# A change to a kernel

A Trainium2 kernel in Tile. Each change is traced through the code before it is run; then its result is given, and at the end why.

## The inputs

From the reference program:

~~~python
kernel_name = 'mk_adaln_d1_jaxref_r4_e2a5cf'
~~~

The reference program's inputs, by name, type and shape:

~~~text
L0_attn_hidden_states: float32 [4, 1024, 256]
L0_attn_Wq: float32 [1024, 256]
L0_attn_Wk: float32 [1024, 256]
L0_attn_Wv: float32 [1024, 256]
L0_attn_Wa: float32 [16, 256]
L0_attn_ba: float32 [16]
L0_attn_Wb: float32 [16, 256]
L0_attn_bb: float32 [16]
L0_attn_conv_q_w: float32 [1024, 1, 4]
L0_attn_conv_q_b: float32 [1024]
L0_attn_conv_k_w: float32 [1024, 1, 4]
L0_attn_conv_k_b: float32 [1024]
L0_attn_conv_v_w: float32 [1024, 1, 4]
L0_attn_conv_v_b: float32 [1024]
L0_attn_Wg: float32 [1024, 256]
L0_attn_bg: float32 [1024]
L0_attn_Wo: float32 [256, 1024]
L0_ffn_router_w: float32 [8, 256]
L0_ffn_w1: float32 [8, 512, 256]
L0_ffn_b1: float32 [8, 512]
L0_ffn_w2: float32 [8, 256, 512]
L0_ffn_b2: float32 [8, 256]
L0_c: float32 [4, 256]
L0_wmod: float32 [256, 1536]
~~~

## The kernel

This version passes the check below. Parts that the changes do not touch are left out, as marked.

~~~python
from contextlib import ExitStack
import concourse.bass as bass
import concourse.tile as tile
from concourse import mybir
from concourse._compat import with_exitstack
F32 = mybir.dt.float32
I32 = mybir.dt.int32
U32 = mybir.dt.uint32
AF = mybir.ActivationFunctionType
ALU = mybir.AluOpType
AX = mybir.AxisListType
PSUM = bass.MemoryType.PSUM
B, D, C, NH, DH, KC = 4, 256, 1024, 16, 64, 4
HP = NH // 2
TC, TH, TE = 32, 16, 8
TP = 2 * TC
BL = 256
NE, NF = 8, 512
P = 128
RW = D + 8
TOK, DIF, FIRST, WHO = D, D + 1, D + 2, D + 4
CLIP = 5.0
SAFE = 4.99
SILU_MIN = -0.28
DOUBTS = 32
# ... lines 26 to 32 stand in the diff
    ("ident", P), ("iota8", NE), ("mask", HP * DH), ("sel", TH * P), ("zw", P + TH - 1), ("bones", 2),
):
    _C[_name] = (_at, _at + _w)
    _at += _w
C_COLS = _at
C_SHORT = P + NE
def apart(tc, later, earlier):
    tc.declare_no_dep(later.ins, earlier.ins, reason="rows of different tokens or places")
def behind(tc, later, *earlier):
    for one in earlier:
        tc.add_manual_dep(
            later.ins,
            one.ins.name,
            mybir.DependencyInfo(mybir.DependencyClass.Sync, mybir.DependencyReason.DATA),
            reason="rows written there",
        )
# ... lines 49 to 53 left out
def modulation(tc, a, modt, run, modc=None):
# ... lines 55 to 58 left out
    with tc.tile_pool(name="m_sb", bufs=1) as mp, tc.tile_pool(
# ... lines 60 to 111 left out
def layernorm(nc, modt, eps):
    def norm_mod(pool, x, shift, scale, name, eng=None):
# ... lines 114 to 116 left out
        mv = pool.tile([P, 2], F32, name=f"{name}_mv")
        nc.vector.bn_aggr(mv, st)
        rs = pool.tile([P, 1], F32, name=f"{name}_rs")
# ... lines 120 to 128 left out
def adaln_block(ctx: ExitStack, tc: tile.TileContext, a: dict, out: bass.AP):
    nc = tc.nc
    nch = a["x"].shape[0]
    x1_dram = nc.dram_tensor("x1_scratch", [nch, P, D], F32, kind="Internal").ap()
# ... lines 133 to 145 left out
    rt = Routes(nc, cst, nch, con, ones, modt)
    chunks(tc, a, nch, con, ones, modt, modc, x1_dram, rt, out)
    blocks(tc, a, nch, con, modt, rt, out)
    with tc.tile_pool(name="n_ps", bufs=1, space=PSUM) as pp:
        ps = pp.tile([1, 1], F32, name="ps_ok")
        nc.tensor.matmul(ps, lhsT=rt.ok[:, 0:1], rhs=ones[:, 0:1], start=True, stop=True)
# ... lines 152 to 156 left out
class Routes:
    def __init__(self, nc, pool, nch, con, ones, modt):
        self.room = nch * P + BL
        dram = lambda name, shape: nc.dram_tensor(name, shape, F32, kind="Internal").ap()
        self.rows = dram("rows_scratch", [NE * self.room + BL, RW])
        self.gates = dram("gates_scratch", [B, D])
        self.nb = 2 * nch * P // BL + NE - 1
        self.next = pool.tile([P, NE], F32, name="next")
        nc.vector.tensor_scalar(self.next, con["iota8"], float(self.room), None, ALU.mult)
        self.before = pool.tile([P, P], F32, name="before")
        nc.vector.tensor_tensor_scan(self.before, ones, con["ident"], 0.0, ALU.mult, ALU.add)
        nc.vector.tensor_tensor(self.before, self.before, con["ident"], ALU.subtract)
        self.zero = pool.tile([P, RW], F32, name="zero_row")
# ... lines 170 to 172 left out
        self.tok, at, self.mark, self.line = toks[:, 0:1], toks[:, 1:2], toks[0:1, 2:3], toks[:, 3:4]
# ... lines 174 to 186 left out
        self.of = pool.tile([P, self.nb], F32, name="of_all")
        self.pad = pool.tile([P, 2, self.nb], F32, name="pad_all")
        self.ok = pool.tile([P, 2], F32, name="ok")
        self.nc, self.pool, self.nch, self.iota8 = nc, pool, nch, con["iota8"]
        self.sent = []
# ... lines 192 to 197 left out
    def plan(self, room):
        nc, pool, nch, iota8 = self.nc, self.pool, self.nch, self.iota8
        NB = self.nb
        NJ = nch * P // BL
        OVER = 1.0 / BL
        at = 0
# ... lines 204 to 232 left out
        of = self.of
# ... lines 234 to 243 left out
        nc.vector.scalar_tensor_tensor(off, off, float(BL), base, op0=ALU.mult, op1=ALU.add)
# ... lines 245 to 252 left out
        row = small("row", NB)
        nc.vector.tensor_reduce(row, pick, AX.X, ALU.add)
        nc.vector.scalar_tensor_tensor(row, iota, float(BL), row, op0=ALU.mult, op1=ALU.add)
# ... lines 256 to 266 left out
    def pads(self):
        nc, of, iota8, pick, NB = self.nc, self.of, self.iota8, self.pick, self.nb
        nch, small = self.nch, self.small
        some = small("some", 2, NE)
        nc.vector.tensor_scalar(some, self.free, 0.0, float(-nch * P), ALU.max, ALU.add)
        for s in range(2):
            nc.vector.tensor_tensor(
                pick,
                of.unsqueeze(2).to_broadcast([P, NB, NE]),
                iota8.unsqueeze(1).to_broadcast([P, NB, NE]),
                ALU.is_equal,
            )
            nc.vector.tensor_tensor(
                pick, pick, some[:, s].unsqueeze(1).to_broadcast([P, NB, NE]), ALU.mult
# ... lines 281 to 283 left out
def chunks(ctx, tc, a, nch, con, ones, modt, modc, x1_dram, rt, out):
    nc = tc.nc
    GA, SB, CB = 0, 1, 2
    ident, iota8 = con["ident"], con["iota8"]
    npair = nch // 2
    wp = ctx.enter_context(tc.tile_pool(name="c_w", bufs=1))
    bp = ctx.enter_context(tc.tile_pool(name="c_buf", bufs=1))
# ... lines 291 to 299 stand in the diff
    def take(pool, shape, name, tag=None, bufs=1, **more):
        tag = tag or name
        assert is_open.get(tag, 0) < bufs, tag
        is_open[tag] = is_open.get(tag, 0) + 1
        if bufs > 1:
            more["bufs"] = bufs
        return pool.tile(shape, F32, name=name, tag=tag, **more)
    def close(*tags):
        for tag in tags:
            is_open[tag] -= 1
            assert is_open[tag] >= 0, tag
    def need(*what):
        assert done.issuperset(what), what
    banks = [0]
    def bank(shape, name):
        banks[0] += 1
        return ps_g.tile(shape, F32, name=name, tag="g")
    half_p = lambda p: slice(p * 64, p * 64 + 64)
    quads = [slice(b * 32, b * 32 + 32) for b in range(B)]
# ... lines 319 to 324 left out
    conv = weight("conv", (P, 3, HP, KC + 1), nc.sync)
# ... lines 326 to 328 left out
    for p in range(2):
        for x in range(2):
            nc.scalar.dma_start(
                w_o[half_p(p)].rearrange("q (h x) d -> q x h d", x=2)[:, x],
                a["w_o"][half_p(x), :, p],
            )
        nc.sync.dma_start(b_gt[half_p(p)], a["b_g"][0, p].rearrange("(h i) -> i h", i=DH))
    bias = wp.tile([1, 2, 2, 2, HP], F32, name="bias")
    for par in range(2):
# ... lines 338 to 343 stand in the diff
    nc.gpsimd.memset(eye, 0.0)
    nc.gpsimd.memset(eye[:, 0 :: TC + 1], 1.0)
    diag = lambda z: z.rearrange("p t s -> p (t s)")[:, 0 : TC * TC : TC + 1]
    zero = bp.tile([P, TC], F32, name="zero")
    nc.gpsimd.memset(zero, 0.0)
    root = bp.tile([P, TC], F32, name="root")
    nc.gpsimd.memset(root, -0.5)
    T_all = bp.tile([P, 4, TE * (TC + 1)], F32, name="T")
    nc.gpsimd.memset(T_all, 0.0)
    T = T_all.rearrange("p x y -> p (x y)")[:, : TC * TC].rearrange("p (s t) -> p s t", t=TC)
    T_blocks = T_all[:, :, : TE * TC].rearrange("p x (s t) -> p x s t", t=TC)
    T_diag = T_all.rearrange("p x y -> p (x y)")[:, : TC * TC : TC + 1]
    hT = [bp.tile([P, 2, 2, B, KC - 1 + TC], F32, name=f"hT{i}") for i in range(2)]
    nc.gpsimd.memset(hT[0][:, :, 0, :, : KC - 1], 0.0)
    def statistics(rows):
        n = len(rows)
        mv = take(s1, [P, n, 2], "mv", padded_shape=[P, 8, 2])
        for i, x in enumerate(rows):
            st = s1.tile([P, 6], F32, name="st")
            nc.vector.bn_stats(st, x)
# ... lines 364 to 373 stand in the diff
        if name == "ln2_h":
            h = rt.h[turn[0] % 2]
            turn[0] += 1
        else:
            h = take(s2, [P, D], name, bufs=2)
        nc.scalar.activation(h[:, :D], x, AF.Identity, scale=stat[0], bias=stat[1])
# ... lines 380 to 384 left out
    def routing(chunks, hs):
        for (c, _), line in zip(chunks, hs):
            h = line[:, :D]
            ps = bank([P, 2, P], "ps_h2")
# ... lines 389 to 411 left out
            one = take(s1, [P, 2, NE], "one")
            nc.vector.tensor_tensor(
                one,
                iota8.unsqueeze(1).to_broadcast([P, 2, NE]),
                idf.unsqueeze(2).to_broadcast([P, 2, NE]),
# ... lines 417 to 419 left out
            nc.vector.tensor_tensor(both, one[:, 0], one[:, 1], ALU.add)
# ... lines 421 to 426 left out
            nc.gpsimd.tensor_tensor(free, free, left, ALU.add)
            yield
            ps = bank([P, 2, NE], "ps_rk")
# ... lines 430 to 443 stand in the diff
            nc.vector.tensor_copy(at, to)
            yield
            for k in range(2):
                one = nc.gpsimd.indirect_dma_start(
                    out=rt.rows,
                    out_offset=bass.IndirectOffsetOnAxis(ap=at[:, k : k + 1], axis=0),
                    in_=line,
                    in_offset=None,
# ... lines 452 to 457 stand in the diff
                nc.gpsimd.memset(rt.mark, 0.0)
            yield
    x_of = {}
    def load_x(c):
        x_of[c] = take(s3, [P, D], "x", bufs=9)
        for there, here in by_batch(a["x"][c], x_of[c]):
            nc.sync.dma_start(here, there)
    def load_kq(hp):
        w = s3.tile([P, 2, 2, P], F32, name="w_kq")
        for x, i in ((KK, 0), (QC, 1)):
# ... lines 468 to 476 stand in the diff
    w_next, v_next = [], []
    by_p = lambda z: z.rearrange("q (p x h) t -> q p x h t", p=2, x=2)
    def project(w, h_t, x, hp, o):
        ps = bank([P, 2 * B, KC - 1 + TC], "ps_q")
        for dc in range(2):
            nc.tensor.matmul(
                ps.rearrange("p y t -> p (y t)"),
                lhsT=w[:, dc],
                rhs=h_t[:, dc].rearrange("p x b t -> p (x b t)"),
                start=(dc == 0),
                stop=(dc == 1),
# ... lines 488 to 499 stand in the diff
    def idle(n):
        for _ in range(n):
            yield
    class Pair:
        def __init__(self, g, x, newer, after):
            self.g, self.x, self.newer, self.after = g, x, newer, after
            self.h_t = hT[g % 2]
        def rows(self):
            xs, after = self.newer or [], self.after
            rows = xs + [x for _, x in after]
            self.old = []
            if rows:
                stat = statistics(rows)
# ... lines 513 to 521 left out
            hs = [normed(x, stat(i), "ln1_h") for i, x in enumerate(xs)]
# ... lines 523 to 535 left out
        def decays(self):
            h_t = self.h_t
            need(("h", self.g))
            ps = bank([P, 2, 2, 2, HP], "ps_ab")
            nc.tensor.matmul(
# ... lines 541 to 545 left out
                skip_group_check=True,
            )
            for par in range(2):
                for dc in range(2):
                    for b, q in enumerate(quads):
                        nc.tensor.matmul(
# ... lines 552 to 556 left out
                            skip_group_check=True,
# ... lines 558 to 584 left out
            self.a_t = take(s2, [P, 2, TC], "a_t", bufs=3)
# ... lines 586 to 591 left out
            done.add(("dec", self.g))
            yield
        def keys_and_queries(self):
            need(("h", self.g), ("halo", self.g))
            kq = self.kq = take(s2, [P, 2, HP, 2, B, TC], "kq", bufs=2)
# ... lines 597 to 605 stand in the diff
                        if i and hp == HP - 1:
                            done.add(("kq", self.g))
                        yield
        def values(self):
            need(("h", self.g), ("halo", self.g))
            self.v = []
# ... lines 612 to 622 stand in the diff
                        ps,
                        lhsT=wg[:, dc],
                        rhs=self.h_t[:, dc, :, :, KC - 1 :].rearrange("p x b t -> p (x b) t"),
# ... lines 626 to 628 left out
                nc.scalar.activation(
                    gate[:, hp].rearrange("p x b t -> p (x b t)"),
                    ps.rearrange("p y t -> p (y t)"),
                    AF.Silu,
                    bias=b_gt[:, hp : hp + 1],
# ... lines 634 to 642 stand in the diff
            kend = self.kend = []
            kmax = take(s1, [P, 32], "kmax")
            for par in range(2):
                kend.append(take(s3, [P, HP, 2, DH], "kend", bufs=3))
                for x in range(2):
                    need(("kq", self.g))
                    hs = slice(4 * x, 4 * x + 4)
                    ps = bank([P, 4, 2, DH], "ps_kt")
                    for i in range(4):
                        nc.tensor.transpose(
                            ps[:, i].rearrange("q p j -> q (p j)"),
                            self.kq[:, 0, 4 * x + i, par].rearrange("q b t -> q (b t)"),
                            ident,
                        )
                    pick = lambda z: z.rearrange("q (p x h) -> q x h p", p=2, x=2)[:, par, hs]
# ... lines 658 to 677 left out
        def triangle(self):
            g, kq, dec, gam = self.g, self.kq, self.dec, self.gam
            need(("kq", g), ("dec", g))
            kk_r = self.kk_r = take(s1, [P, 32, TC], "kk_r")
            dq = self.dq = take(s2, [P, 32, TC], "dq", bufs=2)
# ... lines 683 to 757 left out
            for x in range(2):
                at = [slice(x * TH + y * TE, x * TH + (y + 1) * TE) for y in range(2)]
# ... lines 760 to 786 left out
            Tt = self.Tt = take(s2, [P, 32, TC], "Tt", bufs=2)
# ... lines 788 to 802 left out
        def scaled(self):
            g, kq = self.g, self.kq
# ... lines 805 to 812 left out
            for w in (1, 0):
                for par in range(2):
# ... lines 815 to 824 left out
                    if w == 1:
                        last = take(s3, [P, B, HP], "last", bufs=3)
                        nc.gpsimd.tensor_copy(last.rearrange("q b h -> q h b"), sc[:, :, :, TC - 1])
                        self.last.append(last)
                    close(("kk", "kk_r")[par])
                    if (w, par) == (0, 1):
                        done.add(("scaled", g))
                    yield
        def below(self):
            need(("Tr", self.g))
            kd, Tn, Tr, Tt = self.kd, self.Tn, self.Tr, self.Tt
            ps = bank([P, 32, TH], "ps_t1")
            at = banks[0]
            for n in range(32):
                for q in quads:
# ... lines 840 to 846 stand in the diff
            yield
            ps = bank([P, 32, TH], "ps_t2")
            at = banks[0]
            for n in range(32):
                for q in quads:
                    nc.tensor.matmul(
                        ps[q.start : q.start + TH, n],
                        lhsT=low[q, n],
                        rhs=Tr[q, n],
                        start=True,
                        stop=True,
# ... lines 858 to 864 stand in the diff
                nc.scalar.copy(Tt[top, :, TH:], ps[top])
            done.add(("T", self.g))
            yield
# ... lines 868 to 872 left out
    def in_halves(o, z):
        for x in range(2):
            nc.gpsimd.tensor_copy(
                o[:, x].rearrange("q (h p y) -> q h p y", p=2, y=2),
                z.rearrange("q (p x h) -> q x h p", p=2, x=2)[:, x]
                .unsqueeze(3).to_broadcast([P, HP, 2, 2]),
            )
    def to_channels(g, hs):
        h_t = hT[g % 2]
        if g > 0:
            nc.gpsimd.tensor_copy(h_t[:, :, 0, :, : KC - 1], hT[1 - g % 2][:, :, 1, :, TC:])
        ps = bank([P, 2, 2, B, TC], "ps_h")
        for par, h in enumerate(hs):
# ... lines 886 to 890 left out
        for dc in range(2):
            for b in range(B):
                nc.scalar.activation(
                    h_t[:, dc, :, b, KC - 1 :],
                    ps[:, dc, :, b],
                    AF.Identity,
                    scale=modc[:, dc, 1, b : b + 1],
                    bias=modc[:, dc, 0, b : b + 1],
                )
        done.add(("h", g))
    def halo(g):
        h_t = hT[g % 2]
        nc.gpsimd.tensor_copy(h_t[:, :, 1, :, : KC - 1], h_t[:, :, 0, :, TC:])
        done.add(("halo", g))
# ... lines 905 to 993 stand in the diff
                                rhs=u[q, hp, p],
# ... lines 995 to 1074 stand in the diff
            yield
            nc.gpsimd.tensor_tensor(x1, x1, add, ALU.add)
            close("Tr")
            nc.sync.dma_start(x1_dram[c], x1)
            finished.append((c, x1))
            yield
            nc.sync.dma_start(
# ... lines 1082 to 1089 stand in the diff
                apply_absolute_value=True,
            )
            for b, q in enumerate(quads):
                nc.sync.dma_start(
                    rt.u_dram[b][:, c * TC : (c + 1) * TC].rearrange("n t i -> t n i"),
                    u[q].rearrange("q h p (y i) -> q (h p y) i", y=2),
                )
            close("u")
            yield
            grow = take(s1, [P, 2, 32], "grow")
            nc.vector.tensor_tensor(
                grow,
                most.rearrange("q n z -> q z n"),
                self.pair.k_twice[:, par].unsqueeze(1).to_broadcast([P, 2, 32]),
                ALU.mult,
            )
            close("most")
            grow_t = take(s1, [P, 2, TC], "grow_t")
            nc.vector.transpose(
                grow_t.rearrange("q z t -> q (z t)"), grow.rearrange("q z n -> q (z n)")
            )
            close("grow")
            yield
            for z in range(2):
                at = c * TC
                nc.vector.tensor_tensor_scan(
                    rt.peak[:, z, at + 1 : at + 1 + TC], self.pair.a_t[:, par], grow_t[:, z],
                    rt.peak[:, z, at : at + 1], ALU.mult, ALU.add,
                )
            close("grow_t")
            if par == 1:
                close("a_t", "k_twice")
# ... lines 1122 to 1131 stand in the diff
            if name in streams:
                next(streams[name], None)
        for left in streams.values():
            for _ in left:
                pass
    def preparing(pair):
        return dict(
            n=pair.rows(),
            r=pair.routes(),
            d=pair.decays(),
            k=pair.keys_and_queries(),
            v=pair.values(),
            t=pair.triangle(),
            h=pair.rows_of_k(),
            s=pair.scaled(),
        )
    def sent(chunks, last):
        while True:
            if chunks:
                stat = statistics([x for _, x in chunks])
                yield
                hs = [normed(x, stat(i), "ln2_h") for i, (_, x) in enumerate(chunks)]
                close("rs", "nm")
                yield
                for h in hs:
                    modulated(h)
                yield
                yield from routing(chunks, hs)
                if chunks[-1][0] == last:
                    return
            while not finished:
                yield
            chunks = [finished.pop(0)]
    def loads(first):
        for c in range(first, min(first + 2, nch)):
            load_x(c)
            yield
# ... lines 1169 to 1181 stand in the diff
    )
# ... lines 1183 to 1189 stand in the diff
    close("rs", "nm")
    to_channels(0, hs)
    halo(0)
    newer = [x_of.pop(2 + par) for par in range(2)] if npair > 1 else None
    now = Pair(0, now_x, newer, [])
# ... lines 1195 to 1203 stand in the diff
            newer = [x_of.pop(2 * g + 4 + par) for par in range(2)] if g + 2 < npair else None
            now = Pair(g + 1, x, newer, after)
            streams.update(preparing(now))
            work(streams, PLAN)
        else:
            sending = sent(after, nch - 2)
            for i, name in enumerate(name for name in PLAN if name in streams):
                next(streams[name], None)
                if i % 2:
                    next(sending, None)
# ... lines 1214 to 1220 stand in the diff
    room = take(s2, [P, NH * 2 * TC * B], "plan", tag="kq", bufs=2)
    rt.plan(room)
    for _ in bounds:
        pass
    rt.pads()
    close("kq")
    ok = rt.ok
    ext = s1.tile([P, 2], F32, name="ext")
    nul = S.rearrange("p b h i -> p (b h i)")
    nc.scalar.activation(nul, nul, AF.Identity, scale=0.0, accum_out=ext[:, 1:2])
# ... lines 1231 to 1235 left out
def steps(ctx, tc, a, nch, ones, eps, x1_dram):
    nc = tc.nc
    SA, CA, GA = 0, 1, 2
    wp = ctx.enter_context(tc.tile_pool(name="a_w", bufs=1))
# ... lines 1240 to 1242 left out
    ident, mask, bones, zw = con["ident"], con["mask"], con["bones"], con["zw"]
# ... lines 1244 to 1247 left out
    bp = ctx.enter_context(tc.tile_pool(name="a_buf", bufs=1))
    sp = ctx.enter_context(tc.tile_pool(name="a_tmp", bufs=1))
# ... lines 1250 to 1252 left out
    ps_y = ctx.enter_context(tc.tile_pool(name="a_psy", bufs=1, space=PSUM))
    ps_k = ctx.enter_context(tc.tile_pool(name="a_psk", bufs=1, space=PSUM))
    ps_m = ctx.enter_context(tc.tile_pool(name="a_psm", bufs=2, space=PSUM))
# ... lines 1256 to 1270 left out
    S = [bp.tile([P, HP, DH], F32, name=f"S{b}") for b in range(B)]
    aS = [bp.tile([P, HP, DH], F32, name=f"aS{b}") for b in range(B)]
    ext = bp.tile([P, 3, HP, B, KC - 1 + TC], F32, name="ext")
    kq = [bp.tile([P, TH + half, P], F32, name=f"kq{half}") for half in range(2)]
# ... lines 1275 to 1284 left out
    def pre(i):
# ... lines 1286 to 1296 left out
        ps_s = ps_m.tile([P, 2 * NH], F32, name="ps_s", tag="m")
        nc.tensor.matmul(ps_s, lhsT=ones, rhs=b_ab, start=True, stop=False)
# ... lines 1299 to 1315 left out
        for hp in range(HP):
# ... lines 1317 to 1327 left out
            for w in range(3):
                taps = conv[:, w, hp]
# ... lines 1330 to 1353 left out
        for hp in range(HP):
# ... lines 1355 to 1365 left out
        ps_t = ps_m.tile([NH, 3, P], F32, name="ps_t", tag="m")
# ... lines 1367 to 1372 left out
        for hp in range(HP):
# ... lines 1374 to 1422 left out
        ps_g = ps_k.tile([P, HP * DH], F32, name="ps_g", tag="k")
# ... lines 1424 to 1438 left out
        ps_c = ps_k.tile([P, HP // 2, 2, 64], F32, name="ps_c", tag="k")
# ... lines 1440 to 1445 left out
        ps_o = ps_m.tile([P, D], F32, name="ps_o", tag="m")
# ... lines 1447 to 1455 left out
        x1 = sp.tile([P, D], F32, name="x1")
# ... lines 1457 to 1537 left out
class Doubts:
    def __init__(self, nc, pool, psum, nch, rt):
        self.nc, self.pool, self.psum, self.nch, self.rt = nc, pool, psum, nch, rt
    def parts(self):
        nc, nch, rt, peak = self.nc, self.nch, self.rt, self.rt.peak
        ok = rt.ok[:, 0:1]
        K = DOUBTS
# ... lines 1545 to 1548 left out
        reduce, both = nc.vector.tensor_reduce, nc.vector.tensor_tensor
# ... lines 1550 to 1556 left out
        rank = new(P, nch)
# ... lines 1558 to 1560 left out
        ps = self.psum.tile([P, D], F32, name="ps_yb")
# ... lines 1562 to 1592 left out
        part = new(P, K, nch)
# ... lines 1594 to 1606 left out
        ps = self.psum.tile([P, D], F32, name="ps_yb")
# ... lines 1608 to 1613 left out
        at = new(K, 2, dtype=U32)
# ... lines 1615 to 1633 left out
        yield from (None for _ in range(3))
# ... lines 1635 to 1671 left out
def blocks(ctx, tc, a, nch, con, modt, rt, out):
    nc = tc.nc
    GB = 3
    ident = con["ident"]
    NS = BL // P
    NB, table = rt.nb, rt.table
    kp = ctx.enter_context(tc.tile_pool(name="b_keep", side="right", bufs=1))
    sp = ctx.enter_context(tc.tile_pool(name="b_sb", side="right", bufs=2))
    wp = ctx.enter_context(tc.tile_pool(name="b_w", side="right", bufs=4))
    ps_t = ctx.enter_context(tc.tile_pool(name="b_pst", bufs=2, space=PSUM))
    ps_h = ctx.enter_context(tc.tile_pool(name="b_psh", bufs=4, space=PSUM))
    ps_y = ctx.enter_context(tc.tile_pool(name="b_psy", bufs=2, space=PSUM))
# ... lines 1684 to 1689 left out
    ctx.enter_context(tc.manual_schedule(engines={E.SP, E.PE, E.DVE, E.Activation}))
# ... lines 1691 to 1710 left out
            self.b2 = wp.tile([P, D], F32, name="b2")
# ... lines 1712 to 1715 left out
            ps = ps_t.tile([P, 2, NS, P], F32, name="ps_t")
# ... lines 1717 to 1748 left out
            self.gate = sp.tile([P, NS, D], F32, name="gate")
# ... lines 1750 to 1790 left out
    for one in todo[:3]:
# ... lines 1792 to 1798 left out
    for i, one in enumerate(todo):
# ... lines 1800 to 1807 left out
        now = []
# ... lines 1809 to 1818 left out
    for _ in checks:
        pass
@with_exitstack
def experts(ctx, tc, a, nch, con, norm_mod, modt, x1_dram, out):
    nc = tc.nc
    SB, CB, GB = 1, 2, 3
    ident, iota8 = con["ident"], con["iota8"]
    nsub = min(4, nch)
    wp = ctx.enter_context(tc.tile_pool(name="e_w", bufs=1))
    sp = ctx.enter_context(tc.tile_pool(name="e_sb", bufs=2))
    ps_h = ctx.enter_context(tc.tile_pool(name="e_psh", bufs=3, space=PSUM))
    ps_y = ctx.enter_context(tc.tile_pool(name="e_psy", bufs=3, space=PSUM))
    ps_m = ctx.enter_context(tc.tile_pool(name="e_psm", bufs=2, space=PSUM))
# ... lines 1832 to 1835 left out
    b2 = wp.tile([NE, D], F32, name="b2")
# ... lines 1837 to 1839 left out
        w1.append(wp.tile([P, 2, NF], F32, name=f"w1_{e}"))
        nc.scalar.dma_start(w1[e], a["w1"][e])
        w2.append(wp.tile([P, 4, D], F32, name=f"w2_{e}"))
        nc.scalar.dma_start(w2[e], a["w2"][e])
    for g in range(nch // nsub):
        x1 = sp.tile([P, nsub, D], F32, name="x1e", bufs=3)
# ... lines 1846 to 1873 left out
            one = sp.tile([P, 2, NE], F32, name="one")
# ... lines 1875 to 1947 left out
    nch = x.shape[1] // TC
# ... lines 1949 to 1991 left out
    nch = arrays["x"].shape[0]
# ... lines 1993 to 1998 left out
~~~

## The check

Each version is built for the chip and then run in the instruction-level simulator with its race detector on. The run must end, and the outputs must be finite and agree with the reference within bounds. A version can fail by a data race, a semaphore race, a deadlock, NaN or inf, wrong values, a read of memory that it has not written, or a refusal by the build. The simulator fills memory that was never written with NaN and refuses most reads of bytes that still belong to an earlier tile. Tile gives a tile its slot at its first write; tiles of one tag take their slots in the order in which the code first writes them, while other ready work may be reordered; a deadlock over slots is found when the kernel is built.

## Change 1, to the kernel above

~~~diff
--- before.py
+++ after.py
@@ -26,7 +26,7 @@
 LN_EPS = 1e-5
 NORM_EPS = 1e-12
 GATE_MIN = 0.25
-PLAN = "dkkllbdkllckcnkkllkdllckccnvcvbcbvcvcdkckcdncvccckkbrcckckckknvcrrckcccvkkxkcckckvrkckcttchtttrxtrrhcttrccvccrvthccchvsvhttbctsctccthcttctvtcvctnsccvvvccsrcrnttccsssvtcctsvscbtcrcv"
+PLAN = "llllllllllbbbffffccccccccccceeeeeeeeeeeffffbbbccccccccccceeeeeeeeeeennnnnnnnrrrrrrrrrrrrrrddddddddkkkkkkkkkkkkkkkkkkkkkkkkkkkkkkkkkkvvvvvvvvvvvvvvvvvvvvvvvvvvtttttttttttttttttttttttttttttthhhhhhhhssssssssssssxxxzzzzzzz"
 _C = {}
 _at = 0
 for _name, _w in (
@@ -291,9 +291,9 @@
     s1 = ctx.enter_context(tc.tile_pool(name="c_one", bufs=1))
     s2 = ctx.enter_context(tc.tile_pool(name="c_two", bufs=2))
     s3 = ctx.enter_context(tc.tile_pool(name="c_thr", bufs=3))
-    ps_c = ctx.enter_context(tc.tile_pool(name="c_psc", bufs=3, space=PSUM))
+    ps_c = ctx.enter_context(tc.tile_pool(name="c_psc", bufs=1, space=PSUM))
     ps_s = ctx.enter_context(tc.tile_pool(name="c_pss", bufs=1, space=PSUM))
-    ps_g = ctx.enter_context(tc.tile_pool(name="c_psg", bufs=3, space=PSUM))
+    ps_g = ctx.enter_context(tc.tile_pool(name="c_psg", bufs=4, space=PSUM))
     E = mybir.EngineType
     ctx.enter_context(tc.manual_schedule(engines={E.PE, E.DVE, E.Activation, E.Pool}))
     is_open, done = {}, set()
@@ -338,6 +338,7 @@
         for s in range(2):
             nc.vector.tensor_copy(bias[:, s, :, par], b_ab[:, s])
     QC, KK, VC = 0, 1, 2
+    AS = 1
     S = bp.tile([P, B, HP, DH], F32, name="S")
     nc.gpsimd.memset(S, 0.0)
     eye = bp.tile([P, TH * (TC + 1) + 1], F32, name="eye")
@@ -364,10 +365,11 @@
             nc.vector.bn_aggr(mv[:, i], st)
         rs = take(s1, [P, n], "rs", padded_shape=[P, 8])
         nc.vector.tensor_scalar_add(rs, mv[:, :, 1], LN_EPS)
+        nm = take(s1, [P, n], "nm", padded_shape=[P, 8])
+        nc.vector.tensor_scalar(nm, mv[:, :, 0], -1.0, None, ALU.mult)
+        close("mv")
         nc.gpsimd.tensor_tensor(rs, rs, root[:, :n], ALU.pow)
-        nm = take(s1, [P, n], "nm", padded_shape=[P, 8])
-        nc.vector.scalar_tensor_tensor(nm, mv[:, :, 0], -1.0, rs, op0=ALU.mult, op1=ALU.mult)
-        close("mv")
+        nc.gpsimd.tensor_tensor(nm, nm, rs, ALU.mult)
         return lambda i: (rs[:, i : i + 1], nm[:, i : i + 1])
     turn = [0]
     def normed(x, stat, name):
@@ -430,14 +432,14 @@
             nc.tensor.matmul(ps[:, 0], lhsT=rt.before, rhs=both, start=True, stop=True)
             nc.tensor.matmul(ps[:, 1], lhsT=ones, rhs=both, start=True, stop=True)
             close("both")
-            rank = take(s1, [P, 2, NE], "rank")
-            nc.scalar.copy(rank, ps)
-            yield
-            row = s1.tile([P, NE], F32, name="row")
-            nc.vector.tensor_tensor(row, rank[:, 0], rt.next, ALU.add)
-            nc.vector.tensor_tensor(rt.next, rank[:, 1], rt.next, ALU.add)
-            close("rank")
-            nc.vector.tensor_tensor(one, one, row.unsqueeze(1).to_broadcast([P, 2, NE]), ALU.mult)
+            held = banks[0]
+            yield
+            assert banks[0] < held + 4
+            nc.vector.tensor_tensor(ps[:, 0], ps[:, 0], rt.next, ALU.add)
+            nc.vector.tensor_tensor(
+                one, one, ps[:, 0].unsqueeze(1).to_broadcast([P, 2, NE]), ALU.mult
+            )
+            nc.vector.tensor_tensor(rt.next, ps[:, 1], rt.next, ALU.add)
             nc.vector.tensor_reduce(to, one, AX.X, ALU.add)
             close("one")
             at = s2.tile([P, 2], U32, name="at")
@@ -452,6 +454,10 @@
                 )
                 for other in rt.sent:
                     apart(tc, one, other)
+                assert sum(n <= c for n, _ in blanks) == (c + 1) * NE
+                for n, other in blanks:
+                    if n > c:
+                        apart(tc, one, other)
                 if len(rt.sent) == 4:
                     behind(tc, one, rt.sent.pop(0))
                 rt.sent.append(one)
@@ -468,9 +474,9 @@
             nc.sync.dma_start(w[:, :, i], a["w_qkv"][:, :, x, hp])
         return w
     def load_v(hp):
-        w = s3.tile([P, 2, P], F32, name="w_v", bufs=2)
+        w = s3.tile([P, 2, P], F32, name="w_v", bufs=3)
         nc.sync.dma_start(w, a["w_qkv"][:, :, VC, hp])
-        wg = s3.tile([P, 2, P], F32, name="w_gt", bufs=2)
+        wg = s3.tile([P, 2, P], F32, name="w_gt", bufs=4)
         for p in range(2):
             nc.sync.dma_start(wg[:, :, half_p(p)], a["w_g"][:, :, p, hp * DH : (hp + 1) * DH])
         return w, wg
@@ -488,12 +494,16 @@
             )
         taps = conv[:, x, hp]
         o = o.rearrange("p x b t -> p (x b) t")
-        tap = lambda j: ps[:, :, j : j + TC]
-        nc.scalar.activation(o, tap(0), AF.Identity, scale=taps[:, 0:1], bias=taps[:, KC : KC + 1])
+        nc.scalar.activation(
+            o, ps[:, :, 0:TC], AF.Identity, scale=taps[:, 0:1], bias=taps[:, KC : KC + 1]
+        )
+        return ps, taps, o
+    def convolve(*projected):
         for j in range(1, KC):
-            nc.vector.scalar_tensor_tensor(
-                o, tap(j), taps[:, j : j + 1], o, op0=ALU.mult, op1=ALU.add
-            )
+            for ps, taps, o in projected:
+                nc.vector.scalar_tensor_tensor(
+                    o, ps[:, :, j : j + TC], taps[:, j : j + 1], o, op0=ALU.mult, op1=ALU.add
+                )
     def silu(f):
         f = f.rearrange("p h x b t -> p (h x b t)")
         nc.scalar.activation(f, f, AF.Silu)
@@ -597,9 +607,12 @@
             for hp in range(HP):
                 w = w_next.pop(0)
                 w_next.append(load_kq((hp + 2) % HP))
+                two = []
                 for x, i in ((KK, 0), (QC, 1)):
-                    project(w[:, :, i], self.h_t, x, hp, kq[:, i, hp])
+                    two.append(project(w[:, :, i], self.h_t, x, hp, kq[:, i, hp]))
                     yield
+                convolve(*two)
+                yield
                 if hp % 2:
                     for i in range(2):
                         silu(kq[:, i, hp - 1 : hp + 1])
@@ -612,11 +625,18 @@
             gate = self.gate = take(s2, [P, HP, 2, B, TC], "gate", bufs=2)
             for hp in range(HP):
                 if hp % 2 == 0:
-                    self.v.append(take(s2, [P, 2, 2, B, TC], "v", bufs=6))
-                w, wg = v_next.pop(0)
-                v_next.append(load_v((hp + 1) % HP))
-                project(w, self.h_t, VC, hp, self.v[-1][:, hp % 2])
-                yield
+                    two, wgs = [], []
+                    if hp % 4 == 0:
+                        self.v.append(take(s2, [P, 4, 2, B, TC], "v", bufs=3))
+                    for i in range(2):
+                        w, wg = v_next.pop(0)
+                        v_next.append(load_v((hp + i + 2) % HP))
+                        wgs.append(wg)
+                        two.append(project(w, self.h_t, VC, hp + i, self.v[-1][:, hp % 4 + i]))
+                        yield
+                    convolve(*two)
+                    yield
+                wg = wgs[hp % 2]
                 ps = bank([P, 2 * B, TC], "ps_gt")
                 for dc in range(2):
                     nc.tensor.matmul(
@@ -634,9 +654,9 @@
                 )
                 yield
                 if hp % 2:
-                    silu(self.v[-1])
-                    if hp == HP - 1:
-                        done.add(("v", self.g))
+                    silu(self.v[-1][:, hp % 4 - 1 : hp % 4 + 1])
+                    if hp % 4 == 3:
+                        done.add(("v", self.g, hp // 4))
                     yield
         def rows_of_k(self):
             need(("kq", self.g), ("dec", self.g))
@@ -840,7 +860,7 @@
                     nc.tensor.matmul(ps[q, n], lhsT=kd[q, n], rhs=Tn[q, n], start=True, stop=True)
                 if n % 8 == 7 and n < 31:
                     yield
-                    assert banks[0] < at + 3
+                    assert banks[0] < at + 4
             close("gam", "A")
             low = take(s1, [P, 32, TH], "low", tag="prod")
             nc.scalar.mul(low, ps, -1.0)
@@ -858,7 +878,7 @@
                     )
                 if n % 8 == 7 and n < 31:
                     yield
-                    assert banks[0] < at + 3
+                    assert banks[0] < at + 4
             close("prod", "Tr")
             for q in quads:
                 top = slice(q.start, q.start + TH)
@@ -905,89 +925,119 @@
     class Chunk:
         def __init__(self, pair, par):
             self.pair, self.par, self.c = pair, par, 2 * pair.g + par
-        def passes(self, prev):
+            self.u, self.yT, self.ended = [], [], []
+        def passes(self, x):
             pair, par, g = self.pair, self.par, self.pair.g
-            kq, v, Tt, dq, kend = pair.kq, pair.v, pair.Tt, pair.dq, pair.kend[par]
+            kq, Tt, dq, kend = pair.kq, pair.Tt, pair.dq, pair.kend[par]
+            hs = slice(4 * x, 4 * x + 4)
+            heads = range(4 * x, 4 * x + 4)
             n_of = lambda p, hp: p * 16 + par * 8 + hp
-            yield from prev.outputs() if prev else idle(2)
-            need(("v", g), ("scaled", g), ("kt", g))
-            ps_z = [ps_c.tile([P, HP, DH], F32, name="ps_z", tag="c") for _ in range(2)]
-            for hp in range(HP):
-                for p in range(2):
-                    nc.tensor.matmul(
-                        ps_z[p][:, hp],
-                        lhsT=v[hp // 2][half_p(p), hp % 2, par].rearrange("q b t -> q (b t)"),
-                        rhs=ident[half_p(p), half_p(p)],
-                        start=(hp == 0),
-                        stop=False,
-                        skip_group_check=True,
-                    )
-                if hp == HP // 2 - 1:
-                    yield
-            if par == 1:
-                close("v", "v", "v", "v")
-            yield
-            z = take(s1, [P, 2, HP, DH], "z", tag="o")
-            for hp in range(HP):
-                for p in range(2):
-                    for b, q in enumerate(quads):
+            need(("scaled", g), ("kt", g))
+            ps = take(ps_c, [P, B, 4, 2, TC], "ps_S")
+            for hp in heads:
+                for b in range(B):
+                    for p in range(2):
                         nc.tensor.matmul(
-                            ps_z[p][q, hp],
-                            lhsT=kq[half_p(p), 0, hp, par, b],
-                            rhs=S[half_p(p), b, hp],
-                            start=False,
-                            stop=True,
-                            skip_group_check=True,
-                        )
-                if hp % 2 and hp < HP - 1:
-                    yield
-            for p in range(2):
-                nc.scalar.copy(z[:, p], ps_z[p])
-            yield
-            aS = self.decayed(0)
-            yield
-            need(("T", g))
-            u = self.u = take(s1, [P, HP, 2, DH], "u", bufs=2)
-            for p in range(2):
-                ps = ps_c.tile([P, HP, DH], F32, name="ps_u", tag="c")
-                for hp in range(HP):
-                    for q in quads:
-                        nc.tensor.matmul(
-                            ps[q, hp], lhsT=Tt[q, n_of(p, hp)], rhs=z[q, p, hp], start=True, stop=True
-                        )
-                    if hp == HP // 2 - 1:
-                        yield
-                nc.scalar.copy(u[:, :, p], ps)
-                if p == 0:
-                    yield
-            close("o")
-            if par == 1:
-                close("Tt")
-            yield
-            yield from prev.finish() if prev else idle(3)
-            ps_o = [ps_c.tile([P, HP, DH], F32, name="ps_o", tag="c") for _ in range(2)]
-            for hp in range(HP):
-                for p in range(2):
-                    for b, q in enumerate(quads):
-                        nc.tensor.matmul(
-                            ps_o[p][q, hp],
-                            lhsT=kq[half_p(p), 1, hp, par, b],
-                            rhs=S[half_p(p), b, hp],
-                            start=(hp == 0),
+                            ps[half_p(p), b, hp % 4],
+                            lhsT=S[half_p(p), b, hp],
+                            rhs=kq[half_p(p), :, hp, par, b],
+                            start=(hp % 4 == 0 and b % 2 == 0),
                             stop=False,
                             skip_group_check=True,
                         )
-                if hp % 2 and hp < HP - 1:
+                if hp % 2:
                     yield
+            if par == 1 and self.second("kq"):
+                close("kq")
+            need(("v", g, x))
+            z = take(s1, [P, 4, B, TC], "z")
+            nc.vector.tensor_tensor(
+                z,
+                ps[:, :, :, 0].rearrange("q b h t -> q h b t"),
+                pair.v[x][:, :, par],
+                ALU.add,
+            )
             if par == 1:
-                close("kq")
-            yield
-            def state(b2):
+                close("v")
+            yield
+            aS = self.decayed(x)
+            yield
+            ps_t = bank([P, 4, P], "ps_z")
+            for i in range(4):
+                nc.tensor.transpose(ps_t[:, i], z[:, i].rearrange("q b t -> q (b t)"), ident)
+            close("z")
+            zr = take(s1, [P, 4, 2, DH], "zr")
+            nc.scalar.copy(zr.rearrange("q h p i -> q h (p i)"), ps_t)
+            yield
+            need(("T", g))
+            if not self.u:
+                self.u.append(take(s1, [P, HP, 2, DH], "u", bufs=2))
+            u = self.u[0]
+            ps_u = bank([P, 4, 2, DH], "ps_u")
+            at = banks[0]
+            for hp in heads:
+                for p in range(2):
+                    for q in quads:
+                        nc.tensor.matmul(
+                            ps_u[q, hp % 4, p],
+                            lhsT=Tt[q, n_of(p, hp)],
+                            rhs=zr[q, hp % 4, p],
+                            start=True,
+                            stop=True,
+                        )
+                if hp % 4 == 1:
+                    yield
+                    assert banks[0] < at + 4
+            nc.scalar.copy(u[:, hs], ps_u)
+            close("zr")
+            done.add(("u", self.c, x))
+            if par == 1 and self.second("Tt"):
+                close("Tt")
+            yield
+            fence = None
+            for i in range(2):
+                for hp in heads:
+                    for b in (i, 2 + i):
+                        for p in range(2):
+                            one = nc.tensor.matmul(
+                                ps[half_p(p), b, hp % 4, 1],
+                                lhsT=u[quads[b], hp, p],
+                                rhs=dq[quads[b], n_of(p, hp)],
+                                start=False,
+                                stop=True,
+                                skip_group_check=True,
+                            )
+                            if fence is not None:
+                                behind(tc, one, fence)
+                                fence = None
+                if i == 0:
+                    mark = s1.tile([1, 1], F32, name="mark")
+                    fence = nc.scalar.copy(mark, ps[0:1, 2, 3, 1, TC - 1 :])
+                    behind(tc, fence, one)
+                    yield
+            if not self.yT:
+                self.yT.append(take(s1, [P, HP, B, TC], "yT"))
+            nc.vector.tensor_tensor(
+                self.yT[0][:, hs],
+                ps[:, :, :, 1].rearrange("q b h t -> q h b t"),
+                pair.gate[:, hs, par],
+                ALU.mult,
+            )
+            close("ps_S")
+            done.add(("y", self.c, x))
+            if par == 1:
+                if self.second("dq"):
+                    close("dq")
+                if self.second("gate"):
+                    close("gate")
+            yield
+            for b2 in range(2):
+                bs = slice(2 * b2, 2 * b2 + 2)
                 ps = ps_s.tile([P, 2, HP, DH], F32, name="ps_s")
-                for hp in range(HP):
+                for hp in heads:
                     for i in range(2):
+                        q = quads[2 * b2 + i]
                         for p in range(2):
-                            q = quads[2 * b2 + i]
                             nc.tensor.matmul(
                                 ps[half_p(p), i, hp],
                                 lhsT=kend[q, hp, p],
@@ -995,80 +1045,45 @@
                                 start=True,
                                 stop=True,
                             )
-                    if hp == HP // 2 - 1:
-                        yield
-                nc.vector.tensor_tensor(S[:, 2 * b2 : 2 * b2 + 2], ps, aS, ALU.add)
-                close("aS")
-            yield from state(0)
-            yield
-            aS = self.decayed(1)
-            close("last")
-            yield
-            o = self.o = take(s1, [P, HP, 2, DH], "o")
-            for p in range(2):
-                for hp in range(HP):
-                    for q in quads:
-                        nc.tensor.matmul(
-                            ps_o[p][q, hp],
-                            lhsT=dq[q, n_of(p, hp)],
-                            rhs=u[q, hp, p],
-                            start=False,
-                            stop=True,
-                            skip_group_check=True,
-                        )
-                    if hp == HP // 2 - 1:
-                        yield
-                nc.scalar.copy(o[:, :, p], ps_o[p])
-                if p == 0:
+                nc.vector.tensor_tensor(S[:, bs, hs], ps[:, :, hs], aS[:, bs], ALU.add)
+                if b2 == 0:
                     yield
-            if par == 1:
-                close("dq")
-            yield
-            yield from state(1)
-            close("kend")
-            yield
-        def decayed(self, b2):
-            bs = slice(2 * b2, 2 * b2 + 2)
-            aS = take(s1, [P, 2, HP, DH], "aS")
+            close("aS")
+            if self.second("kend"):
+                close("kend")
+            yield
+        def second(self, what):
+            self.ended.append(what)
+            return self.ended.count(what) == 2
+        def decayed(self, x):
+            hs = slice(4 * x, 4 * x + 4)
+            aS = take(s1, [P, B, 4, DH], "aS", bufs=AS)
             nc.gpsimd.tensor_tensor(
-                aS.rearrange("q b h i -> q (b h) i"),
-                S[:, bs].rearrange("q b h i -> q (b h) i"),
-                self.pair.last[self.par][:, bs].rearrange("q b h -> q (b h)").unsqueeze(2)
-                .to_broadcast([P, 2 * HP, DH]),
+                aS,
+                S[:, :, hs],
+                self.pair.last[self.par][:, :, hs].unsqueeze(3).to_broadcast([P, B, 4, DH]),
                 ALU.mult,
             )
+            if self.second("last"):
+                close("last")
             return aS
-        def outputs(self):
-            yT = self.yT = take(s1, [P, HP, B, TC], "yT")
-            for x in range(2):
-                hs = slice(4 * x, 4 * x + 4)
-                ps = bank([P, 4, B, TC], "ps_y")
-                for i in range(4):
-                    nc.tensor.transpose(
-                        ps[:, i].rearrange("q b t -> q (b t)"),
-                        self.o[:, 4 * x + i].rearrange("q p i -> q (p i)"),
-                        ident,
-                    )
-                nc.vector.tensor_tensor(yT[:, hs], ps, self.pair.gate[:, hs, self.par], ALU.mult)
-                if x == 0:
-                    yield
-            close("o")
-            if self.par == 1:
-                close("gate")
-            yield
         def finish(self):
-            c, x1 = self.c, self.pair.x[self.par]
+            c, x1, yT = self.c, self.pair.x[self.par], self.yT[0]
             ps_w = bank([P, D], "ps_w")
+            at = banks[0]
             for hp in range(HP):
+                if hp % 4 == 0:
+                    need(("y", c, hp // 4))
                 nc.tensor.matmul(
                     ps_w,
-                    lhsT=self.yT[:, hp].rearrange("q b t -> q (b t)"),
+                    lhsT=yT[:, hp].rearrange("q b t -> q (b t)"),
                     rhs=w_o[:, hp],
                     start=(hp == 0),
                     stop=(hp == HP - 1),
                 )
                 if hp == HP // 2 - 1:
                     yield
+                    assert banks[0] < at + 4
             close("yT")
             add = take(s1, [P, D], "add", tag="Tr", padded_shape=[P, 2 * D])
             nc.vector.tensor_tensor(add, ps_w, modt[:, GA], ALU.mult)
@@ -1082,8 +1097,10 @@
                 out[c].rearrange("(h b t) d -> b h (t d)", h=2, b=B),
                 x1_dram[c].rearrange("(b h t) d -> b h (t d)", h=2, b=B),
             )
+            yield
         def bounds(self):
-            c, par, u = self.c, self.par, self.u
+            need(("u", self.c, 0), ("u", self.c, 1))
+            c, par, u = self.c, self.par, self.u[0]
             most = take(s1, [P, 32, 2], "most")
             nc.vector.tensor_reduce(
                 most, u.rearrange("q h p (n i) -> q (h p n) i", n=4), AX.X, ALU.max,
@@ -1122,10 +1139,18 @@
             yield
     g_dram = nc.dram_tensor("g_scratch", [npair, 2, 32, B, TC], F32, kind="Internal").ap()
     rows = rt.rows[: NE * rt.room].rearrange("(e n p) d -> n p e d", e=NE, p=P)
-    blank = iter(range(nch + BL // P))
+    blank = iter([(n, e) for n in range(nch + BL // P) for e in range(NE)])
+    blanks = []
     def clear(count):
-        for _, n in zip(range(count), blank):
-            nc.sync.dma_start(rows[n], rt.zero.unsqueeze(1).to_broadcast([P, NE, RW]))
+        for _, (n, e) in zip(range(count), blank):
+            one = nc.sync.dma_start(rows[n][:, e], rt.zero)
+            for other in rt.sent:
+                apart(tc, one, other)
+            blanks.append((n, one))
+    def clears():
+        for _ in range(6):
+            clear(3)
+            yield
     finished = []
     def work(streams, plan):
         for name in plan:
@@ -1169,13 +1194,16 @@
     def both_of(pair, prev):
         chunks = [Chunk(pair, par) for par in range(2)]
         one = [prev] + chunks[:1]
-        def passes():
-            for c, before in zip(chunks, one):
-                yield from c.passes(before)
+        def passes(x):
+            for c in chunks:
+                yield from c.passes(x)
+        def finishes():
+            for before in one:
+                yield from before.finish() if before else idle(4)
         def bounds():
             for before in one:
                 yield from before.bounds() if before else idle(3)
-        return chunks[-1], passes(), bounds()
+        return chunks[-1], dict(c=passes(0), e=passes(1), f=finishes(), b=bounds())
     nc.sync.dma_start(
         rt.rows[NE * rt.room :].rearrange("(s p) d -> p s d", p=P),
         rt.zero.unsqueeze(1).to_broadcast([P, BL // P, RW]),
@@ -1183,7 +1211,7 @@
     for c in range(min(6, nch)):
         load_x(c)
     w_next += [load_kq(0), load_kq(1)]
-    v_next.append(load_v(0))
+    v_next += [load_v(0), load_v(1)]
     now_x = [x_of.pop(par) for par in range(2)]
     stat = statistics(now_x)
     hs = [normed(x, stat(i), "ln1_h") for i, x in enumerate(now_x)]
@@ -1195,9 +1223,8 @@
     work(preparing(now), PLAN)
     prev = None
     for g in range(npair):
-        clear(3)
-        prev, passes, bounds = both_of(now, prev)
-        streams = dict(l=now.below(), c=passes, b=bounds, x=loads(2 * g + 6))
+        prev, streams = both_of(now, prev)
+        streams.update(l=now.below(), x=loads(2 * g + 6), z=clears())
         after, finished[:] = list(finished), []
         if g + 1 < npair:
             x = newer
@@ -1214,7 +1241,7 @@
             work(streams, "")
     bounds = prev.bounds()
     next(bounds)
-    for part in (prev.outputs(), prev.finish(), sending, sent([], nch - 1)):
+    for part in (prev.finish(), sending, sent([], nch - 1)):
         for i, _ in enumerate(part):
             if i % 2:
                 next(bounds, None)
~~~

### Trace

1. Hunks in order.
- `PLAN`: streams now run in blocks, with letters l b f c e f b c e n r d k v t h s x z.
- PSUM pools: `ps_c` bufs 3 to 1, `ps_g` bufs 3 to 4.
- `AS = 1`, the bufs of tag `aS`.
- `statistics`: `nm` is negated on VectorE, then multiplied by `rs` on GpSimd.
- `routing`: `rank` and `row` go; VectorE reads and writes the PSUM tile `ps_rk` directly.
- Scatter: an assert on `blanks`, and `apart` from later blanks.
- `w_v` bufs 3, `w_gt` bufs 4.
- `project` split into `project` and `convolve`; keys and values convolve in twos.
- `v` becomes [P,4,2,B,TC], bufs 3.
- Bank asserts raised to 4.
- `passes(x)` rewritten per four heads: `ps_S`, `z`, `ps_z`, `zr`, `ps_u`, `u`, `mark`, `yT`, `ps_s`, `aS`; `outputs` removed.
- `finish` and `bounds` gain `need` calls; `finish` gains a yield.
- `clear` writes one (n, e) block per DMA; `clears` makes 6 x 3 per pair.
- Streams c, e, f, b, z; two `load_v` at the start.

2. PSUM space. `ps_S` is 4·4·2·32·4 B = 4096 B, 2 banks. `ps_s` is 2·8·64·4 B = 4096 B, 2 banks. `ps_g` is 4 slots of at most 2 KiB (`ps_z`, `ps_u`: 512 fp32). Total 8 banks, which fits exactly.

3. Does the assert `sum(n <= c ...) == (c + 1) * NE` hold? Each trip g clears 18 blocks, at the end of `PLAN`, until `blank` runs out. Chunk 0 finishes in trip 0 (second f), chunk 1 in trip 1 (first f). Trip 1 routes chunk 0 with 18 blanks, needing 8. Before the last trip, trip g≥2 routes chunks 2g−3 and 2g−2, needing 8(2g−1) = 16g−8 against 18g. In the last trip `z` is not among the names taken from `streams` before `preparing`... it is: `streams.update(..., z=clears())` precedes, and `sending` interleaves; chunks up to 2g−2 are still covered. The final chunks need 8·nch = 16·npair ≤ 18·npair. The assert holds. The total (nch+2)·8 is covered when 18·npair ≥ 16·npair+16, npair ≥ 8.

4. `clear` uses `zip(range(count), blank)`, with range first, so no element of `blank` is lost. The `apart` calls: a scatter of chunk c writes at row `rt.next` plus rank, at most (c+1)·128 rows into an expert's room, so blocks n ≤ c. Blanks with n > c are disjoint. A new blank issued after scatters up to chunk c has n > c by the assert. Both declarations are true of the addresses.

5. Does `below` keep the bank assert? Ten l in a row, no other `bank` call between its yields. In `passes`, the `ps_u` yield is followed by the same stream; routing's `held` likewise. In the last trip `sending` is interleaved: one step per two names, one bank at most per step; `at + 4` holds for `ps_t1` (3 yields, 1 sending step).

6. Stream lengths. `passes(x)` yields: 2 (hp odd), after z, after aS, after zr, 1 in `ps_u`, after u, fence, after yT, b2=0, end: 11. `PLAN` gives 10 c before the 10 e. Count of "cccccccccc" is 10, of the first e run "eeeeeeeeee" 10. So the question is what is still open after 10 steps of c.

7. Step by step for c, chunk par 0: next 1 stops at hp=1, 2 at hp=3, 3 after z, 4 after aS, 5 after zr, 6 in `ps_u`, 7 after u, 8 at the fence, 9 after `close("ps_S")`, 10 at `if b2 == 0: yield`. `close("aS")` lies after b2=1, in step 11. So `aS` is still open after ten c.

8. Then e starts: step 1 takes `ps_S` (closed, fine), step 4 calls `self.decayed(1)`, which runs `take(s1, ..., "aS", bufs=AS)` with AS = 1. `take` asserts `is_open.get(tag, 0) < bufs`, 1 < 1 fails. This depends on the count of c, so the string is recounted: "llllllllll bbb ffff cccccccccc c?" The text reads `ffffccccccccccceeeeeeeeeeeffff`: c run "ccccccccccc" is 11 characters, e run "eeeeeeeeeee" 11. Step 6 miscounted; with 11, step 11 closes `aS` and the assert passes. The second block `bbbccccccccccceeeeeeeeeee` is also 11 and 11.

9. f: `finish` yields at hp=3, after add, after the store, and the new one: 4, matching ffff and `idle(4)`. Tag `yT` (bufs 1): first f closes prev's, chunk 0 takes it, second f closes it. Tag `u` (bufs 2): prev's closes in the first bbb (u close at second step). Tag `Tr` for `add`: `below` has 3+1+3+1 = 8 yields, closing `Tr` within ten l. `v` bufs 3: both tiles close at par 1, before the next pair's v. `kq`, `gate`, `dq`, `Tt` close on second use. In the last trip, prev.bounds needs `u` of both halves, done after `work(streams, "")`.

10. Written-bits in `ps_S`. Each b is 4·2·32 = 256 fp32, so b 0,1 share bank 0 and b 2,3 bank 1. `start` is true at hp%4 = 0, b = 0 and 2, for both p, clearing each bank on partitions of half p. Later matmuls hit clear columns and overwrite. The second group (`start=False`) adds onto slot 1, whose bits are set. By the Trainium skill (PSUM), a VectorE read does not change bits, so the read for `z` is harmless.

11. Values. Slot 0 is S^T·k, added to `v` in channel layout, transposed to rows; the old code formed v^T + k·S in the same sign. Slot 1 is S^T·q + u^T·dq, the transpose of the old o. `ps` dims [b,h] are rearranged to [h,b] as `yT` and `gate` need. `S[:, :, hs]` of half x is touched only by stream x; `aS` is formed before S is overwritten.

12. Row tiles into one bank. The Trainium skill (PSUM) says different row tiles must not write one bank together. The second group: i=0 has b=0 (rows 0–31, bank 0) and b=2 (bank 1); i=1 has b=1, b=3 behind the fence, which waits on the last matmul of i=0; matmuls complete in order. Against the first group, the read for `z` lies between through data dependence. First group: p=0 and p=1 are different row tiles into one bank but different quadrants. `ps_u`: row tile q writes quadrant q only. `ps_s`: i selects the bank, unchanged across b2 through slot reuse. The fence covers the same-quadrant case in the second group.

13. `mark` reads `ps[0:1, 2, 3, 1, 31]`, written in group one. ScalarE reading bank 1 is ordered by Tile and by `behind`. Only the first i=1 matmul (bank 0) has the manual edge; later ones follow in order.

14. Routing ops take one PSUM input each; writing `ps[:, 0]` in fp32 is legal. `ps[:, :, hs]` of `ps_s` reads only the written half. `nm·rs` on GpSimd stays on the same partitions.

15. Weights: `w_gt` holds 2 popped plus 2 loaded, 4; `w_v` load 4 waits on the project of the first, already issued. SBUF: `o` removed, `v` total unchanged per partition at 12 KiB, growth small.

16. No fault was found certain. The riskiest new access is the i=1 accumulation into `ps_S` from other row tiles, closed by `behind(tc, one, fence)`; then the blank DMAs, closed by step 4. Residual risk lies in the detector's view of `apart` and in unseen lines. The forecast is a pass.

Verdict before the run: it passes the check (chance of passing: 66 in 100).

### Result

The version passed the check.

## Why change 1 passed

A near version failed with a data race:

~~~text
PsumBankConflict: PSUM bank conflict (core 0): PE WRITE(ps_S_1210) and the earlier PE WRITE(ps_S_1210) both use PSUM bank 0, partitions 0-31, and nothing orders them: the earlier instruction is PE instruction #570 and engine PE is only synchronized with PE instructions through #569. PSUM collision: two Tensor Engine matmuls from different row tiles (stationary operands at SBUF partitions 0 and 32, tiling mode 32x64) write the same PSUM bank quadrant (partitions 0-63 and 0-63) without ordering. The PE array runs different row tiles of one tiling mode concurrently; on trn2 this is NRT error 1004 (PSUM_COLLISION) at 4 or more fp32 columns per matmul and silently wrong sums at 1-2 columns.
[cut]
~~~

From that version to this one (the hunks that bear on the fault; 2 others are left out):

~~~diff
--- before.py
+++ after.py
@@ -934,13 +934,13 @@
             n_of = lambda p, hp: p * 16 + par * 8 + hp
             need(("scaled", g), ("kt", g))
-            ps = take(ps_c, [P, 4, B, 2, TC], "ps_S")
+            ps = take(ps_c, [P, B, 4, 2, TC], "ps_S")
             for hp in heads:
                 for b in range(B):
                     for p in range(2):
                         nc.tensor.matmul(
-                            ps[half_p(p), hp % 4, b],
+                            ps[half_p(p), b, hp % 4],
                             lhsT=S[half_p(p), b, hp],
                             rhs=kq[half_p(p), :, hp, par, b],
-                            start=(hp % 2 == 0 and b == 0),
+                            start=(hp % 4 == 0 and b % 2 == 0),
                             stop=False,
                             skip_group_check=True,
@@ -995,23 +995,31 @@
                 close("Tt")
             yield
-            for hp in heads:
-                for p in range(2):
-                    for b, q in enumerate(quads):
-                        nc.tensor.matmul(
-                            ps[half_p(p), hp % 4, b, 1],
-                            lhsT=u[q, hp, p],
-                            rhs=dq[q, n_of(p, hp)],
-                            start=False,
-                            stop=True,
-                            skip_group_check=True,
-                        )
-                if hp % 4 == 1:
+            fence = None
+            for i in range(2):
+                for hp in heads:
+                    for b in (i, 2 + i):
+                        for p in range(2):
+                            one = nc.tensor.matmul(
+                                ps[half_p(p), b, hp % 4, 1],
+                                lhsT=u[quads[b], hp, p],
+                                rhs=dq[quads[b], n_of(p, hp)],
+                                start=False,
+                                stop=True,
+                                skip_group_check=True,
+                            )
+                            if fence is not None:
+                                behind(tc, one, fence)
+                                fence = None
+                if i == 0:
+                    mark = s1.tile([1, 1], F32, name="mark")
+                    fence = nc.scalar.copy(mark, ps[0:1, 2, 3, 1, TC - 1 :])
+                    behind(tc, fence, one)
                     yield
             if not self.yT:
                 self.yT.append(take(s1, [P, HP, B, TC], "yT"))
             nc.vector.tensor_tensor(
-                self.yT[0][:, hs].rearrange("q h b t -> q (h b) t"),
-                ps.rearrange("q h b i t -> q (h b) i t")[:, :, 1],
-                pair.gate[:, hs, par].rearrange("q h b t -> q h (b t)"),
+                self.yT[0][:, hs],
+                ps[:, :, :, 1].rearrange("q b h t -> q h b t"),
+                pair.gate[:, hs, par],
                 ALU.mult,
             )
@@ -1026,5 +1034,5 @@
             for b2 in range(2):
                 bs = slice(2 * b2, 2 * b2 + 2)
-                ps = ps_s.tile([P, 2, 4, DH], F32, name="ps_s")
+                ps = ps_s.tile([P, 2, HP, DH], F32, name="ps_s")
                 for hp in heads:
                     for i in range(2):
@@ -1032,5 +1040,5 @@
                         for p in range(2):
                             nc.tensor.matmul(
-                                ps[half_p(p), i, hp % 4],
+                                ps[half_p(p), i, hp],
                                 lhsT=kend[q, hp, p],
                                 rhs=u[q, hp, p],
@@ -1038,5 +1046,5 @@
                                 stop=True,
                             )
-                nc.vector.tensor_tensor(S[:, bs, hs], ps, aS[:, bs], ALU.add)
+                nc.vector.tensor_tensor(S[:, bs, hs], ps[:, :, hs], aS[:, bs], ALU.add)
                 if b2 == 0:
                     yield
~~~

The place most at risk is the second group into `ps_S`, where `lhsT=u[quads[b], hp, p]` starts at partition 0, 32, 64 or 96, so each b is another row tile. The rule is in the message and in the Trainium skill (PSUM): matmuls from different row tiles of one tiling mode must not write one bank and quadrant without ordering.

The near version had `[P, 4, B, 2, TC]`. One head takes 4·2·32 = 256 fp32, so all four b of a head lay in one bank, issued back to back on the same `half_p(p)`. The message gives stationary operands at partitions 0 and 32, bank 0, output partitions 0-63: likely b = 0 and b = 1 with p = 0.

This version has `[P, B, 4, 2, TC]`, so b 0, 1 use the first bank and b 2, 3 the second. `for b in (i, 2 + i)` gives each bank one row tile per pass. The ScalarE copy into `mark` waits on the last matmul of i = 0, and `behind(tc, one, fence)` holds back the first of i = 1. `ps_s` is back at the kernel's original `[P, 2, HP, DH]`: 512 fp32 per i, one bank per row tile. The near version's `[P, 2, 4, DH]` put both i in one bank; the message shown does not report that conflict; it names `ps_S`.

The trace in hindsight. The forecast was right. Step 12 decided it, with the bank split of step 10. Step 6 was false: "`PLAN` gives 10 c before the 10 e"; all four runs are 11 long, as step 8 recounted. Step 15 was true in "unchanged per partition at 12 KiB": a `v` tile is 4·2·4·32·4 = 4096 B, three make 12288 B, and the old six of 2048 B also make 12288 B, so that figure stands. Step 9 was false in "u close at second step": in `bounds`, `close("u")` stands before the first `yield`, so it runs in the first step; the first `bbb` closes `u` either way. Step 5 rested on left-out routing lines. The result settles both asserts; it settles the `apart` doubt for the simulator, not for the chip.

To carry over. When a rewrite makes matmuls take `lhsT` from different 32-partition starts into one PSUM tile, compute the bank and partitions of each output from the tile's axis order. Where two row tiles of one tiling mode write the same bank and quadrant of one PSUM tile, look for a wait or an explicit drain between them.
